# A change to a kernel

A Trainium2 kernel in raw Bass. Each change is traced through the code before it is run; then its result is given, and at the end why.

## The inputs

From the reference program:

~~~python
kernel_name = 'mk_adj_resnorm_d1_adj_r2_ecdd06'
_drawn_inputs = setup_inputs
def setup_inputs(seed: int=0):
    np.random.seed(seed)
    _w = jnp.asarray
    def _rec_inputs():
        import jax
        import jax.numpy as jnp
        _gk = jax.random.key(seed)
        x = 7.22e-05 + 1 * jax.random.normal(jax.random.fold_in(_gk, 1), (4096, 512), jnp.float32)
        _w = (1.0 + jnp.arange(4096, dtype=jnp.float32)) ** (-0.5)
        _w = _w / _w.mean()
        _pij = jnp.clip(0.000488281 * _w[:, None] * _w[None, :], 0.0, 1.0)
        _a = jax.random.uniform(jax.random.fold_in(_gk, 2), (4096, 4096)) < _pij
        _af = _a.astype(jnp.float32)
        adj = _af
        return (x, adj)
    x, adj = _rec_inputs()
    def _L0_gnn_setup():
        import jax, jax.numpy as jnp
        import numpy as np
        N = 4096
        D = 512
        key = jax.random.key(seed)
        ks = jax.random.split(key, 13)
        w_scale = 1.0 / np.sqrt(D)
        inp = {'query': jax.random.normal(ks[0], (N, D), dtype=jnp.float32), 'key': jax.random.normal(ks[1], (N, D), dtype=jnp.float32), 'value': jax.random.normal(ks[2], (N, D), dtype=jnp.float32), 'adj_matrix': jax.random.randint(ks[3], (N, N), 0, 2).astype(jnp.float32), 'Wq': jax.random.normal(ks[4], (D, D), dtype=jnp.float32) * w_scale, 'bq': jax.random.normal(ks[5], (D,), dtype=jnp.float32) * 0.01, 'Wk': jax.random.normal(ks[6], (D, D), dtype=jnp.float32) * w_scale, 'bk': jax.random.normal(ks[7], (D,), dtype=jnp.float32) * 0.01, 'Wv': jax.random.normal(ks[8], (D, D), dtype=jnp.float32) * w_scale, 'bv': jax.random.normal(ks[9], (D,), dtype=jnp.float32) * 0.01, 'Wm': jax.random.normal(ks[10], (D, D), dtype=jnp.float32) * w_scale, 'bm': jax.random.normal(ks[11], (D,), dtype=jnp.float32) * 0.01}
        return inp
    _L0_gnn_all = _L0_gnn_setup()
    _L0_gnn_in = {k: v for k, v in _L0_gnn_all.items() if k in ('key', 'value', 'Wq', 'bq', 'Wk', 'bk', 'Wv', 'bv', 'Wm', 'bm')}
    del _L0_gnn_all
    return {'x': x, 'adj': adj, 'L0_gnn_key': _L0_gnn_in['key'], 'L0_gnn_value': _L0_gnn_in['value'], 'L0_gnn_Wq': _L0_gnn_in['Wq'], 'L0_gnn_bq': _L0_gnn_in['bq'], 'L0_gnn_Wk': _L0_gnn_in['Wk'], 'L0_gnn_bk': _L0_gnn_in['bk'], 'L0_gnn_Wv': _L0_gnn_in['Wv'], 'L0_gnn_bv': _L0_gnn_in['bv'], 'L0_gnn_Wm': _L0_gnn_in['Wm'], 'L0_gnn_bm': _L0_gnn_in['bm']}
def setup_inputs(seed=0):
    import zlib
    import numpy as np
    out = dict(_drawn_inputs(seed))
    spreads = {}
    factors = {'L0_gnn_bq': 61.364, 'L0_gnn_bk': 64.0, 'L0_gnn_bv': 6.99, 'L0_gnn_bm': 6.509}
    for name, (base, spread) in spreads.items():
        noise = np.random.default_rng([zlib.crc32(name.encode()), seed]).standard_normal(out[name].shape)
        drawn = base * np.exp(spread * noise) if base else spread * noise
        out[name] = jnp.asarray(drawn.astype(out[name].dtype))
    for name, factor in factors.items():
        out[name] = (out[name] * factor).astype(out[name].dtype)
    return out
~~~

## The kernel

This version passes the check below. Parts that the changes do not touch are left out, as marked.

~~~python
from contextlib import ExitStack, contextmanager
import concourse.bass as bass
from concourse import mybir
F32 = mybir.dt.float32
BF16 = mybir.dt.bfloat16
I32 = mybir.dt.int32
ALU = mybir.AluOpType
ACT = mybir.ActivationFunctionType
AX_X = mybir.AxisListType.X
P = 128
N = 4096
D = 512
DC = D // P
T = N // P
HT = T // 2
G8 = P // HT
GK = N // G8
CH = 3
SLOTS = CH * P
GS = SLOTS // G8
SPC = P // G8
MAXR = -(-GK // GS)
NB = N // 512
HALVES = 2 * T
KV = 3
INV_SCALE = 1.0 / float(N) ** 0.5
MASKED = -1e9
TINY = 1e-5
C_ID = 0
C_DESC = C_ID + P
C_GRP = C_DESC + GK
C_SEL = C_GRP + P
C_BK = C_SEL + HT
C_BA = C_BK + 1
C_THR = C_BA + T
C_NEG = C_THR + MAXR - 1
C_EPS = C_NEG + 1
C_CUT = C_EPS + 1
C_B = C_CUT + T
C_ALL = C_B + 3 * DC
@contextmanager
def strided(eng, start, stop, step):
    with eng.Fori(0, (stop - start) // step) as m:
        yield m * step + start
def build(nc, adj_tiles, adj_cols, kv_rows, value, x, xT, wq, wk, wv, wmT, bm, consts, out):
    with ExitStack() as ctx:
        def sb(name, shape, dt=F32):
            return ctx.enter_context(nc.sbuf_tensor(name, shape, dt))
        def sem(name):
            return ctx.enter_context(nc.semaphore(name))
        bank = [ctx.enter_context(nc.psum_tensor(f"bank{i}", [P, 512], F32)) for i in range(8)]
        cst = sb("cst", [P, C_ALL])
        ident = cst[:, C_ID:C_ID + P]
        descending = cst[:, C_DESC:C_DESC + GK]
        group_mask = cst[:, C_GRP:C_GRP + P].rearrange("p (g s) -> p g s", g=G8)
        cut_select = cst[0:3 * T, C_CUT:C_CUT + T]
        tile_select = cst[:, C_SEL:C_SEL + HT]
        qT = sb("qT", [P, DC, N])
        G = sb("G", [P, DC, D])
        beta = sb("beta", [P, D])
        vsum = sb("vsum", [P, D])
        ones = sb("ones", [P, P])
        left = sb("left", [P, 2, GK])
        c_cols = sb("c_cols", [P, T])
        c_cuts = sb("c_cuts", [P, 3, T])
        c_cut = sb("c_cut", [P, T], BF16)
        c_rows = sb("c_rows", [3 * T, P], BF16)
        ones_bf = sb("ones_bf", [3 * T, P], BF16)
        slots = sb("slots", [P, 2, GS])
        index = sb("index", [P, T, 2 * CH], I32)
        neg_max = sb("neg_max", [P, T])
# ... lines 72 to 74 left out
        O = sb("O", [P, T, D])
# ... lines 76 to 81 left out
        kv = sb("kv", [P, KV, CH, 2 * D])
# ... lines 83 to 87 left out
        beta_row = kv_flat[0:1, 4096:4096 + D]
        bm_row = kv_flat[0:1, 4608:4608 + D]
        adj_g = sb("adj_g", [P, KV, CH, P])
        keyT = sb("keyT", [P, CH, D])
        v_acc = keyT[:, 0:2, :].rearrange("p c d -> p (c d)")
        c_part = keyT[:, 2, :]
        work = sb("work", [P, 2064])
        prodT = work[:, 0:2 * SLOTS].rearrange("p (b s) -> p b s", b=2)
        probT = work[:, 2 * SLOTS:4 * SLOTS].rearrange("p (b s) -> p b s", b=2)
        score = work[:, 4 * SLOTS:5 * SLOTS]
        M = work[:, 0:DC * D].rearrange("p (a d) -> p a d", a=DC)
        u_col = work[:, 2048:2052]
        w_col = work[:, 2052:2056]
        kappa = work[:, 2056:2057]
        c_tile = sb("c_tile", [P, 2, P], BF16)
        one_hot = c_tile[:, :, :].rearrange("p b r -> p (b r)")
        index_now = sb("index_now", [P, KV, 2 * CH], I32)
        chunk_max = sb("chunk_max", [P, 2])
        new_max = sb("new_max", [P, 2])
        alpha = sb("alpha", [P, 2])
        p_rest = sb("p_rest", [P, 2])
        p_sum = sb("p_sum", [P, 2])
        l_add = sb("l_add", [P, 2])
        spread = sb("spread", [P, CH, G8, SPC])
        x_buf = [kv_flat[:, i * 512:(i + 1) * 512] for i in range(4)]
        on_buf = [kv_flat[:, 3072 + i * 512:3072 + (i + 1) * 512] for i in range(2)]
        onT_buf = [kv_flat[:, 4096 + i * 512:4096 + (i + 1) * 512].rearrange("p (a r) -> p a r", a=DC)
# ... lines 115 to 128 left out
        filled = sem("filled")
# ... lines 130 to 141 left out
        c_sb = sem("c_sb")
        left_sb = sem("left_sb")
        lead_sb = sem("lead_sb")
        lead_ps = sem("lead_ps")
        kv_zeroed = sem("kv_zeroed")
        rounds_ready = sem("rounds_ready")
        took = sem("took")
        cuts_sb = sem("cuts_sb")
        spread_sb = sem("spread_sb")
        spread_ps = sem("spread_ps")
        index_ready = sem("index_ready")
        index_copied = sem("index_copied")
        gathered = [sem(f"gathered{i}") for i in range(KV)]
        keyT_ps = sem("keyT_ps")
        keyT_sb = sem("keyT_sb")
        c_ready = sem("c_ready")
        score_ps = sem("score_ps")
        prodT_sb = sem("prodT_sb")
        prod_ps = sem("prod_ps")
        abs_sb = sem("abs_sb")
        tiny_sb = sem("tiny_sb")
        masked = sem("masked")
# ... lines 164 to 173 left out
        pv_ps = sem("pv_ps")
# ... lines 175 to 189 left out
        rstd_sb = sem("rstd_sb")
        fin_sb = sem("fin_sb")
        stored = [sem(f"stored{i}") for i in range(2)]
        FILLS = 5
        TAKES = 4 * GS // 8
        x_tiles = x.rearrange("(r t) d -> t r d", t=T)
        out_tiles = out.rearrange("(r t) d -> t r d", t=T)
        v_rows = value.rearrange("(b p k) d -> b p (k d)", p=P, k=2)
        def one(ap, i):
            return ap[bass.ds(i, 1)].rearrange("a p n -> p (a n)")
        def cols(ap, start, n):
            return ap[:, bass.ds(start, n)]
        def wait_apart(eng, s, value):
            eng.wait_ge(s, value)
            eng.sem_inc(passed, 1)
        def tile_steps(eng, step):
            step(0, 0, 0, True, False, False)
            step(1, 0, 1, True, True, False)
            with eng.Fori(0, (T - 2) // 6) as m:
                for j in range(6):
                    step(m * 6 + (2 + j), m * 2 + (2 + j) // KV, 2 + j, True, True, True)
            step(T, T // KV, T % 6, False, True, True)
            step(T + 1, (T + 1) // KV, (T + 1) % 6, False, False, True)
        @contextmanager
        def more_rounds(eng):
            eng.wait_ge(rounds_ready, 1)
            n = eng.value_load(rounds_i[0:1, 0:1], min_val=0, max_val=MAXR - 1)
            with eng.If(n > 0):
                with eng.Fori(0, n) as m:
                    yield m + 1
        IN_BUF = [len(range(b, T, KV)) for b in range(KV)]
# ... lines 221 to 227 left out
            def load_values(b, i):
                sp.wait_ge(v_added, b + 1)
                sp.dma_start(v_buf[i], one(v_rows, b)).then_inc(v_in[i], 16)
            def load_xT(nb, j):
                sp.wait_ge(c_ps, nb + 1)
                sp.dma_start(xT_buf[j], xT[bass.ds(nb, 1)].rearrange("a p d n -> p (a d) n")
                             ).then_inc(xT_in[j], 16)
# ... lines 235 to 254 left out
            def store(t, s):
                sp.wait_ge(fin_sb, t + 1)
                sp.dma_start(one(out_tiles, t), fin_buf[s % 2]).then_inc(stored[s % 2], 16)
# ... lines 258 to 266 left out
        def _(pool):
            nc.gpsimd.memset(v_acc, 0.0).then_inc(v_added, 2)
            def add_values(start, stop):
                with strided(pool, start, stop, 2) as b:
                    for j in range(2):
                        pool.wait_ge(v_in[j], b * 8 + 16)
                        pool.wait_ge(v_added, b + (j + 2))
                        nc.gpsimd.tensor_tensor(v_acc, v_acc, v_buf[j], ALU.add).then_inc(v_added, 1)
            add_values(0, 6)
            pool.wait_ge(prep_ps, 2 * DC + 5)
            pool.wait_ge(prep_sb, 2 * DC + 5)
            nc.gpsimd.memset(kv_flat, 0.0).then_inc(kv_zeroed, 1)
            add_values(6, 2 * NB)
            pool.wait_ge(kv_zeroed, 1)
            def gather(r, t, b, wait):
                n = r * T + t
                if wait:
                    wait_apart(pool, prodT_sb, n - (KV - 1))
                nc.gpsimd.tensor_copy(index_now[:, b, :], index[:, bass.ds(t, 1), :].rearrange("p a c -> p (a c)")
                                      ).then_inc(index_copied, 1)
                wait_apart(pool, index_copied, n + 1)
                for c in range(CH):
                    pool.indirect_dma_start(
                        adj_g[:, b, c, :], None, adj_cols,
                        bass.IndirectOffsetOnAxis(index_now[:, b, CH + c:CH + c + 1], 0),
                    ).then_inc(gathered[b], 16)
                if wait:
                    wait_apart(pool, pv_ps, n - (KV - 1))
                for c in range(CH):
                    pool.indirect_dma_start(
                        kv[:, b, c, :], None, kv_rows,
                        bass.IndirectOffsetOnAxis(index_now[:, b, c:c + 1], 0),
                        bounds_check=N - 1, oob_is_err=False,
                    ).then_inc(gathered[b], 16)
            def gather_round(r):
                wait_apart(pool, index_ready, r * (4 * CH) + 2 * CH)
                for t in range(KV + 2):
                    gather(r, t, t % KV, t >= KV)
# ... lines 305 to 307 left out
                for t in range(HT - 2, HT + 1):
                    if t == HT:
                        wait_apart(pool, index_ready, r * (4 * CH) + 4 * CH)
                    gather(r, t, t % KV, True)
                with strided(pool, HT + 1, T, KV) as t:
# ... lines 313 to 323 left out
        def _(pe):
# ... lines 325 to 358 left out
            def project(nb, j, a):
                if a == 0:
                    pe.wait_ge(xT_in[j], nb * 8 + (16 - 8 * j))
                pe.wait_ge(q_sb, nb * DC + (a + 1))
                for d in range(DC):
                    mm = nc.tensor.matmul(bank[2 + a % 2][:, :], M[:, d, a * P:(a + 1) * P],
                                          xT_buf[j][:, d, :], start=(d == 0), stop=(d == DC - 1))
                mm.then_inc(q_ps, 1)
            def project_c(nb, j):
                pe.wait_ge(c_part_sb, nb * DC + DC)
                pe.wait_ge(c_sb, nb + 1)
                for k in range(4):
                    mm = nc.tensor.matmul(bank[4 + j][:, k:k + 1], c_part[:, k * P:(k + 1) * P], ones[:, 0:1],
                                          start=True, stop=True)
                mm.then_inc(c_ps, 1)
# ... lines 374 to 392 left out
            def block_step(nb, j, h):
                for a in range(DC):
                    project(nb - 1, 1 - j, a)
                    scan(nb, h, 2 * a)
                    scan(nb, h, 2 * a + 1)
                project_c(nb - 1, 1 - j)
# ... lines 399 to 403 left out
            def spread_slots(r, h):
                for c in range(CH):
                    pe.wait_ge(spread_sb, r * (2 * CH) + (h * CH + c + 1))
                    nc.tensor.matmul(bank[6 + h][:, c * HT:(c + 1) * HT],
                                     spread[:, c, :, :].rearrange("p g s -> p (g s)"), tile_select,
                                     start=True, stop=True).then_inc(spread_ps, 1)
# ... lines 410 to 413 left out
            project_c(NB - 1, 1)
            pe.wait_ge(v_added, 2 + 2 * NB)
            pe.wait_ge(lead_sb, 5)
            for k in range(2):
                mm = nc.tensor.matmul(bank[0][:, :], ones[:, :], v_acc[:, k * D:(k + 1) * D],
                                      start=(k == 0), stop=(k == 1))
            mm.then_inc(lead_ps, 1)
            nc.tensor.matmul(bank[1][0:1, 0:P], small[:, 42:43], ident, start=True, stop=True).then_inc(lead_ps, 1)
            pe.wait_ge(q_sb, NB * DC + 2)
            pe.wait_ge(c_sb, NB + 2)
            pe.wait_ge(cuts_sb, 6)
            nc.tensor.transpose(bank[2][0:3 * T, 0:P], c_cuts[:, :, :].rearrange("p c t -> p (c t)"), ident
                                ).then_inc(lead_ps, 1)
            spread_slots(0, 1)
            def attend(r):
                wait_apart(pe, index_ready, r * (4 * CH) + 4 * CH)
                def step(t, third, s, new, mid, old):
                    n, p = r * T + t, s % 2
                    def keys(c):
                        if not (s < 1 and c < 2):
                            pe.wait_ge(keyT_sb, n * CH + (c - 1))
                        ps = bank[4 + (s * CH + c) % 2]
                        for a in range(DC):
                            mm = nc.tensor.transpose(ps[:, a * P:(a + 1) * P], kv[:, s % KV, c, a * P:(a + 1) * P],
                                                     ident)
                        mm.then_inc(keyT_ps, 1)
                    def scores(c):
                        pe.wait_ge(keyT_sb, n * CH + (c + 1))
                        ps = bank[6 + p][:, c * P:(c + 1) * P]
                        for a in range(DC):
                            mm = nc.tensor.matmul(ps, keyT[:, c, a * P:(a + 1) * P], cols(qT[:, a, :], t * P, P),
                                                  start=False, stop=(a == DC - 1), skip_group_check=True)
                        return mm
                    def values(c):
                        return nc.tensor.matmul(bank[2 + p][:, :], probT[:, p, c * P:(c + 1) * P],
                                                kv[:, (s - 2) % KV, c, D:2 * D], start=(c == 0), stop=(c == CH - 1))
                    if old:
                        pe.wait_ge(probT_sb, n - 1)
                        if s >= 4:
                            pe.wait_ge(o_sb, n - 3)
                        for c in range(CH - 1):
                            values(c)
                    if mid:
                        pe.wait_ge(prodT_sb, n)
                        if s >= 2:
                            pe.wait_ge(masked, n - 1)
                        for c in range(CH):
                            mm = nc.tensor.transpose(bank[0][:, c * P:(c + 1) * P],
                                                     prodT[:, 1 - p, c * P:(c + 1) * P], ident)
                        mm.then_inc(prod_ps, 1)
                    if old:
                        values(CH - 1).then_inc(pv_ps, 1)
                    if new:
                        pe.wait_ge(gathered[s % KV], (r * IN_BUF[s % KV] + (third + 1)) * (32 * CH))
                        keys(0)
                        keys(1)
                    if new:
                        pe.wait_ge(c_ready, n + 1)
                        if s >= 2:
                            pe.wait_ge(prodT_sb, n - 1)
                        nc.tensor.matmul(bank[6 + p][:, 0:SLOTS], ones_bf[:, :],
                                         c_tile[0:3 * T, p, :].unsqueeze(1).broadcast_to([3 * T, CH, P]),
                                         start=True, stop=False, skip_group_check=True)
                        scores(0)
                        keys(2)
                        scores(1)
                    if mid:
                        pe.wait_ge(weight_sb, n)
                        if s >= 2:
                            pe.wait_ge(probT_sb, n - 1)
                        for c in range(CH):
                            mm = nc.tensor.transpose(bank[1][:, c * P:(c + 1) * P], score[:, c * P:(c + 1) * P], ident)
                        mm.then_inc(probT_ps, 1)
                    if new:
                        scores(2).then_inc(score_ps, 1)
                tile_steps(pe, step)
            attend(0)
            with more_rounds(pe) as r:
                spread_slots(r, 0)
                spread_slots(r, 1)
                attend(r)
            def out_step(t, s, new, old):
                if new:
                    pe.wait_ge(on_sb, t + 1)
                    if s >= 2:
                        pe.wait_ge(onT_sb, t - 1)
                    for a in range(DC):
                        mm = nc.tensor.transpose(bank[4 + s % 2][:, a * P:(a + 1) * P],
                                                 on_buf[s % 2][:, a * P:(a + 1) * P], ident)
                    mm.then_inc(onT_ps, 1)
                if old:
                    pe.wait_ge(onT_sb, t)
                    if s >= 3:
                        pe.wait_ge(y_sb, t - 2)
                    for a in range(DC):
                        mm = nc.tensor.matmul(bank[6 + s % 2][:, :], onT_buf[(s - 1) % 2][:, a, :], G[:, a, :],
                                              start=(a == 0), stop=(a == DC - 1))
                    mm.then_inc(y_ps, 1)
            for t in range(4):
                out_step(t, t, True, t >= 1)
# ... lines 514 to 518 left out
        def _(act):
            act.sem_inc(q_sb, 2)
            act.sem_inc(c_sb, 2)
            act.wait_ge(prep_sb, DC + 3)
            with strided(act, 0, NB, 2) as nb:
                for j in range(2):
                    for a in range(DC):
                        act.wait_ge(q_ps, nb * DC + (DC * j + a + 1))
                        nc.scalar.activation(cols(qT[:, a, :], nb * 512 + 512 * j, 512), bank[2 + a % 2][:, :],
                                             ACT.Identity, bias=u_col[:, a:a + 1]).then_inc(q_sb, 1)
                    act.wait_ge(c_ps, nb + (j + 3))
                    nc.scalar.activation(cols(c_cols, nb * 4 + 4 * j, 4), bank[4 + j][:, 0:4],
                                         ACT.Identity, bias=kappa).then_inc(c_sb, 1)
            def attend(r, first):
                def size_of_scores(n):
                    act.wait_ge(prod_ps, n)
                    nc.scalar.activation(score, bank[0][:, 0:SLOTS], ACT.Abs).then_inc(abs_sb, 1)
                def step(t, third, s, new, mid, old):
                    n, p = r * T + t, s % 2
                    def copy_keys(c):
                        act.wait_ge(keyT_ps, n * CH + (c + 1))
                        if s >= 1:
                            act.wait_ge(score_ps, n)
                        nc.scalar.activation(keyT[:, c, :], bank[4 + (s * CH + c) % 2][:, :], ACT.Copy
                                             ).then_inc(keyT_sb, 1)
                    if mid:
                        size_of_scores(n)
                    if new:
                        copy_keys(0)
                        copy_keys(1)
                    if mid:
                        q = 1 - p
                        act.wait_ge(new_max_sb, n)
                        if not first:
                            nc.scalar.activation(alpha[:, q:q + 1], cols(neg_max, t - 1, 1), ACT.Exp,
                                                 bias=new_max[:, q:q + 1], scale=-1.0).then_inc(alpha_sb, 1)
                        nc.scalar.activation(p_rest[:, q:q + 1], cst[:, C_NEG:C_NEG + 1], ACT.Exp,
                                             bias=new_max[:, q:q + 1]).then_inc(exp_sb, 1)
                        nc.scalar.activation(score, score, ACT.Exp, bias=new_max[:, q:q + 1],
                                             accum_out=p_sum[:, q:q + 1]).then_inc(exp_sb, 1)
                    if new:
                        copy_keys(2)
                    if mid:
                        act.wait_ge(probT_ps, n)
                        if s >= 3:
                            act.wait_ge(pv_ps, n - 2)
                        nc.scalar.activation(probT[:, q, :], bank[1][:, 0:SLOTS], ACT.Copy).then_inc(probT_sb, 1)
                tile_steps(act, step)
            attend(0, True)
            with more_rounds(act) as r:
                attend(r, False)
            act.wait_ge(rest_sb, 1)
            nc.scalar.activation(p_all, neg_max[:, :], ACT.Exp, bias=cst[:, C_NEG:C_NEG + 1]).then_inc(end_exp, 1)
            def out_step(t, s, new, old):
                if new:
                    act.wait_ge(onT_ps, t + 1)
                    if s >= 2:
                        act.wait_ge(y_ps, t - 1)
                    nc.scalar.activation(onT_buf[s % 2].rearrange("p a r -> p (a r)"), bank[4 + s % 2][:, :], ACT.Copy
                                         ).then_inc(onT_sb, 1)
                if old:
                    act.wait_ge(mean_sb, t - 1)
                    nc.scalar.activation(std[:, s % 2:s % 2 + 1], mean_var[:, s % 2, 1:2], ACT.Sqrt,
                                         bias=cst[:, C_EPS:C_EPS + 1]).then_inc(std_sb, 1)
            for t in range(4):
                out_step(t, t, True, t >= 2)
# ... lines 585 to 590 left out
        def _(dve):
            dve.sem_inc(joined_sb, 4)
            dve.sem_inc(stored[0], 16)
            dve.sem_inc(stored[1], 16)
            nc.vector.memset(ones[:, :], 1.0).then_inc(filled, 1)
            nc.vector.memset(ones_bf[:, :], 1.0).then_inc(filled, 1)
            nc.vector.memset(one_hot, 0.0).then_inc(filled, 1)
            dve.wait_ge(filled, 3)
            nc.vector.memset(one_hot[:, 127:128], 1.0).then_inc(filled, 1)
            dve.wait_ge(cst_in, 16)
            nc.vector.tensor_tensor(small[:, 0:DC], cst[:, C_B:C_B + DC], cst[:, C_B + DC:C_B + 2 * DC], ALU.mult
                                    ).then_inc(filled, 1)
            def join(k, i):
                dve.wait_ge(adj_in[i], (k - i) * 4 + 16)
                dve.wait_ge(joined_used, k + 1)
                nc.vector.tensor_scalar(joined[i % 2], adj_buf[i], 0.0, None, ALU.not_equal
                                        ).then_inc(joined_sb, 1)
            def project_c(nb, j):
                dve.wait_ge(xT_in[j], nb * 8 + (16 - 8 * j))
                dve.wait_ge(prep_sb, DC + 3)
                dve.wait_ge(c_ps, nb + 2)
                for d in range(DC):
                    if d == 0:
                        nc.vector.tensor_scalar(c_part, xT_buf[j][:, d, :], w_col[:, d:d + 1], None, ALU.mult
                                                ).then_inc(c_part_sb, 1)
                    else:
                        dve.wait_ge(c_part_sb, nb * DC + d)
                        nc.vector.scalar_tensor_tensor(c_part, xT_buf[j][:, d, :], w_col[:, d:d + 1], c_part,
                                                       ALU.mult, ALU.add).then_inc(c_part_sb, 1)
            def join_block(nb, j):
                for i in range(8):
                    join(nb * 8 + i, i % 4)
                    if i == 4:
                        project_c(nb - 1, 1 - j)
# ... lines 625 to 651 left out
            def number_joined(h):
                dve.wait_ge(joined_used, (h + 1) * (HALVES // 2) + 2)
                nc.vector.scalar_tensor_tensor(left[:, h, :], bank[h][:, :], 0.0, descending, ALU.is_gt, ALU.mult
                                               ).then_inc(lead_sb, 1)
                dve.wait_ge(lead_sb, 2 * h + 1)
                nc.vector.tensor_scalar(bank[h][:, :], left[:, h, :], 0.0, 0.0, ALU.is_gt, ALU.add,
                                        accum_out=small[:, 40 + h:41 + h]).then_inc(lead_sb, 1)
                dve.wait_ge(lead_sb, 2 * h + 2)
            def take(r, h):
                for i in range(0, GS, 8):
                    k = h * (TAKES // 2) + i // 4
                    if k:
                        wait_apart(dve, took, r * TAKES + k)
                    nc.vector.max(slots[:, h, i:i + 8], left[:, h, :]).then_inc(took, 1)
                    wait_apart(dve, took, r * TAKES + (k + 1))
                    nc.vector.match_replace(left[:, h, :], slots[:, h, i:i + 8], left[:, h, :], 0.0
                                            ).then_inc(took, 1)
                for c in range(CH):
                    nc.vector.tensor_tensor(spread[:, c, :, :], group_mask,
                                            slots[:, h, c * SPC:(c + 1) * SPC].unsqueeze(1)
                                            .broadcast_to([P, G8, SPC]), ALU.mult).then_inc(spread_sb, 1)
            def index_slots(r, h):
                dve.wait_ge(spread_ps, r * (2 * CH) + (h + 1) * CH)
                tiles = slice(h * HT, (h + 1) * HT)
                for c in range(CH):
                    v = bank[6 + h][:, c * HT:(c + 1) * HT]
                    nc.vector.tensor_scalar(index[:, tiles, c], v, -float(G8), cst[:, C_BK:C_BK + 1],
                                            ALU.mult, ALU.add).then_inc(index_ready, 1)
                    nc.vector.scalar_tensor_tensor(index[:, tiles, CH + c], v, -float(G8 * T),
                                                   cst[:, C_BA + h * HT:C_BA + (h + 1) * HT],
                                                   ALU.mult, ALU.add).then_inc(index_ready, 1)
            for nb in range(2, NB // 2):
                join_block(nb, nb % 2)
# ... lines 685 to 691 left out
            number_joined(1)
            nc.vector.tensor_tensor(small[:, 42:43], small[:, 40:41], small[:, 41:42], ALU.max).then_inc(lead_sb, 1)
            take(0, 1)
            dve.wait_ge(c_sb, NB + 2)
            for k in range(2):
                rest = c_cuts[:, 2, :] if k else c_cols[:, :]
                if k:
                    dve.wait_ge(cuts_sb, 3)
                nc.vector.tensor_copy(c_cut[:, :], rest).then_inc(cuts_sb, 1)
                dve.wait_ge(cuts_sb, 3 * k + 1)
                nc.vector.tensor_copy(c_cuts[:, k, :], c_cut[:, :]).then_inc(cuts_sb, 1)
                dve.wait_ge(cuts_sb, 3 * k + 2)
                nc.vector.tensor_tensor(c_cuts[:, 2, :], rest, c_cuts[:, k, :], ALU.subtract).then_inc(cuts_sb, 1)
            dve.wait_ge(lead_ps, 1)
            nc.vector.tensor_copy(vsum[:, :], bank[0][:, :]).then_inc(lead_sb, 1)
            dve.wait_ge(lead_ps, 2)
            nc.vector.tensor_reduce(small[0:1, 43:44], bank[1][0:1, 0:P], AX_X, ALU.max).then_inc(lead_sb, 1)
            dve.wait_ge(lead_ps, 3)
            nc.vector.tensor_copy(c_rows[:, :], bank[2][0:3 * T, 0:P]).then_inc(lead_sb, 1)
            index_slots(0, 1)
            dve.wait_ge(lead_sb, 8)
            nc.vector.tensor_scalar(small[0:1, 44:44 + MAXR - 1], cst[0:1, C_THR:C_THR + MAXR - 1], small[0:1, 43:44],
                                    0.0, ALU.is_lt, ALU.add, accum_out=small[0:1, 60:61]).then_inc(lead_sb, 1)
            dve.wait_ge(lead_sb, 9)
            nc.vector.tensor_copy(rounds_i[:, :], small[0:1, 60:61]).then_inc(rounds_ready, 1)
            def attend(r, first):
                def step(t, third, s, new, mid, old):
                    n, p = r * T + t, s % 2
                    if new:
                        nc.vector.tensor_scalar(c_tile[0:3 * T, p, :], c_rows[:, :], cols(cut_select, t, 1), None,
                                                ALU.mult).then_inc(c_ready, 1)
                    if mid:
                        q = 1 - p
                        dve.wait_ge(prod_ps, n)
                        prod = bank[0][:, 0:SLOTS]
                        dve.wait_ge(abs_sb, n)
                        nc.vector.tensor_scalar(score, score, TINY, MASKED, ALU.is_lt, ALU.mult
                                                ).then_inc(tiny_sb, 1)
                        dve.wait_ge(tiny_sb, n)
                        nc.vector.tensor_tensor(score, score, prod, ALU.add).then_inc(masked, 1)
                        dve.wait_ge(masked, n)
                        nc.vector.tensor_reduce(chunk_max[:, q:q + 1], score, AX_X, ALU.max, negate=True
                                                ).then_inc(max_sb, 1)
                        dve.wait_ge(max_sb, n)
                        if first:
                            nc.vector.tensor_scalar(new_max[:, q:q + 1], chunk_max[:, q:q + 1], -MASKED, None,
                                                    ALU.min).then_inc(new_max_sb, 1)
                        else:
                            nc.vector.tensor_tensor(new_max[:, q:q + 1], chunk_max[:, q:q + 1],
                                                    cols(neg_max, t - 1, 1), ALU.min).then_inc(new_max_sb, 1)
                    if old:
                        dve.wait_ge(pv_ps, n - 1)
                        acc = O[:, bass.ds(t - 2, 1), :].rearrange("p a d -> p (a d)")
                        if first:
                            nc.vector.tensor_copy(acc, bank[2 + p][:, :]).then_inc(o_sb, 1)
                        else:
                            nc.vector.scalar_tensor_tensor(acc, acc, alpha[:, p:p + 1], bank[2 + p][:, :],
                                                           ALU.mult, ALU.add).then_inc(o_sb, 1)
                    if mid:
                        dve.wait_ge(exp_sb, n * 2)
                        nc.vector.tensor_scalar(score, score, p_rest[:, q:q + 1], None, ALU.subtract
                                                ).then_inc(weight_sb, 1)
                        l = cols(denom, t - 1, 1)
                        nc.vector.scalar_tensor_tensor(l if first else l_add[:, q:q + 1], p_rest[:, q:q + 1],
                                                       -float(SLOTS), p_sum[:, q:q + 1], ALU.mult, ALU.add
                                                       ).then_inc(denom_sb if first else sum_sb, 1)
                        if not first:
                            dve.wait_ge(alpha_sb, n - T)
                            dve.wait_ge(sum_sb, n - T)
                            nc.vector.scalar_tensor_tensor(l, l, alpha[:, q:q + 1], l_add[:, q:q + 1],
                                                           ALU.mult, ALU.add).then_inc(denom_sb, 1)
                        nc.vector.tensor_copy(cols(neg_max, t - 1, 1), new_max[:, q:q + 1]).then_inc(state_sb, 1)
                    if new:
                        dve.wait_ge(score_ps, n + 1)
                        nc.vector.tensor_tensor(prodT[:, p, :], bank[6 + p][:, 0:SLOTS],
                                                adj_g[:, s % KV, :, :].rearrange("p c r -> p (c r)"), ALU.mult
                                                ).then_inc(prodT_sb, 1)
                tile_steps(dve, step)
                dve.wait_ge(o_sb, r * T + T)
                dve.wait_ge(denom_sb, r * T + T)
                dve.wait_ge(state_sb, r * T + T)
# ... lines 773 to 785 left out
            dve.wait_ge(end_l, 2)
            def out_step(t, s, new, mid, old):
                if new:
                    if s >= 2:
# ... lines 790 to 820 left out
def layout(adj, key, value, x, Wq, Wk, Wv, Wm, bq, bk, bv, bm):
    import numpy as np
    a = adj.reshape(P, T, GK, 2, G8 // 2)
    const = np.zeros((P, C_ALL), np.float32)
# ... lines 825 to 831 left out
    const[:, C_THR:C_THR + MAXR - 1] = [GS * q for q in range(1, MAXR)]
    const[:, C_NEG] = MASKED
    const[:, C_EPS] = 1e-5
    const[:3 * T, C_CUT:C_CUT + T] = np.tile(np.eye(T), (3, 1))
    for i, b in enumerate((bq, bk, bv)):
        const[:, C_B + i * DC:C_B + (i + 1) * DC] = b.reshape(DC, P).T
    return {
# ... lines 839 to 849 left out
def kernel(x, adj, L0_gnn_key, L0_gnn_value, L0_gnn_Wq, L0_gnn_bq, L0_gnn_Wk, L0_gnn_bk, L0_gnn_Wv, L0_gnn_bv,
# ... lines 851 to 858 left out
    args = {n: nc.dram_tensor(n, a.shape, mybir.dt.from_np(a.dtype), kind="ExternalInput").ap()
            for n, a in arrays.items()}
    out = nc.dram_tensor("out", (N, D), F32, kind="ExternalOutput").ap()
# ... lines 862 to 865 left out
~~~

## The check

Each version is built for the chip and then run in the instruction-level simulator with its race detector on. The run must end, and the outputs must be finite and agree with the reference within bounds. A version can fail by a data race, a semaphore race, a deadlock, NaN or inf, wrong values, a read of memory that it has not written, or a refusal by the build. The simulator fills memory that was never written with NaN and refuses most reads of bytes that still belong to an earlier tile.

## Change 1, to the kernel above

~~~diff
--- before.py
+++ after.py
@@ -35,8 +35,7 @@
 C_THR = C_BA + T
 C_NEG = C_THR + MAXR - 1
 C_EPS = C_NEG + 1
-C_CUT = C_EPS + 1
-C_B = C_CUT + T
+C_B = C_EPS + 1
 C_ALL = C_B + 3 * DC
 @contextmanager
 def strided(eng, start, stop, step):
@@ -53,7 +52,6 @@
         ident = cst[:, C_ID:C_ID + P]
         descending = cst[:, C_DESC:C_DESC + GK]
         group_mask = cst[:, C_GRP:C_GRP + P].rearrange("p (g s) -> p g s", g=G8)
-        cut_select = cst[0:3 * T, C_CUT:C_CUT + T]
         tile_select = cst[:, C_SEL:C_SEL + HT]
         qT = sb("qT", [P, DC, N])
         G = sb("G", [P, DC, D])
@@ -62,10 +60,6 @@
         ones = sb("ones", [P, P])
         left = sb("left", [P, 2, GK])
         c_cols = sb("c_cols", [P, T])
-        c_cuts = sb("c_cuts", [P, 3, T])
-        c_cut = sb("c_cut", [P, T], BF16)
-        c_rows = sb("c_rows", [3 * T, P], BF16)
-        ones_bf = sb("ones_bf", [3 * T, P], BF16)
         slots = sb("slots", [P, 2, GS])
         index = sb("index", [P, T, 2 * CH], I32)
         neg_max = sb("neg_max", [P, T])
@@ -88,19 +82,22 @@
         beta_row = kv_flat[0:1, 4096:4096 + D]
         bm_row = kv_flat[0:1, 4608:4608 + D]
         adj_g = sb("adj_g", [P, KV, CH, P])
-        keyT = sb("keyT", [P, CH, D])
-        v_acc = keyT[:, 0:2, :].rearrange("p c d -> p (c d)")
-        c_part = keyT[:, 2, :]
+        keyT = sb("keyT", [P, DC, SLOTS])
+        keyT_flat = keyT[:, :, :].rearrange("p a s -> p (a s)")
+        v_acc = keyT_flat[:, 0:2 * D]
+        c_part = keyT_flat[:, 2 * D:3 * D]
         work = sb("work", [P, 2064])
-        prodT = work[:, 0:2 * SLOTS].rearrange("p (b s) -> p b s", b=2)
-        probT = work[:, 2 * SLOTS:4 * SLOTS].rearrange("p (b s) -> p b s", b=2)
-        score = work[:, 4 * SLOTS:5 * SLOTS]
+        probT = work[:, 0:2 * SLOTS].rearrange("p (b s) -> p b s", b=2)
+        score = work[:, 2 * SLOTS:3 * SLOTS]
+        size = work[:, 3 * SLOTS:4 * SLOTS]
+        q_tile = work[:, 4 * SLOTS:4 * SLOTS + D].rearrange("p (a r) -> p a r", a=DC)
         M = work[:, 0:DC * D].rearrange("p (a d) -> p a d", a=DC)
         u_col = work[:, 2048:2052]
         w_col = work[:, 2052:2056]
         kappa = work[:, 2056:2057]
-        c_tile = sb("c_tile", [P, 2, P], BF16)
-        one_hot = c_tile[:, :, :].rearrange("p b r -> p (b r)")
+        adjT = sb("adjT", [P, SLOTS])
+        spread = adjT[:, :].rearrange("p (c g s) -> p c g s", c=CH, g=G8)
+        one_hot = sb("one_hot", [P, 2 * P], BF16)[:, :]
         index_now = sb("index_now", [P, KV, 2 * CH], I32)
         chunk_max = sb("chunk_max", [P, 2])
         new_max = sb("new_max", [P, 2])
@@ -108,7 +105,6 @@
         p_rest = sb("p_rest", [P, 2])
         p_sum = sb("p_sum", [P, 2])
         l_add = sb("l_add", [P, 2])
-        spread = sb("spread", [P, CH, G8, SPC])
         x_buf = [kv_flat[:, i * 512:(i + 1) * 512] for i in range(4)]
         on_buf = [kv_flat[:, 3072 + i * 512:3072 + (i + 1) * 512] for i in range(2)]
         onT_buf = [kv_flat[:, 4096 + i * 512:4096 + (i + 1) * 512].rearrange("p (a r) -> p a r", a=DC)
@@ -146,18 +142,19 @@
         kv_zeroed = sem("kv_zeroed")
         rounds_ready = sem("rounds_ready")
         took = sem("took")
-        cuts_sb = sem("cuts_sb")
         spread_sb = sem("spread_sb")
         spread_ps = sem("spread_ps")
         index_ready = sem("index_ready")
         index_copied = sem("index_copied")
+        adj_gathered = [sem(f"adj_gathered{i}") for i in range(KV)]
         gathered = [sem(f"gathered{i}") for i in range(KV)]
+        adjT_ps = sem("adjT_ps")
+        adjT_sb = sem("adjT_sb")
+        q_tile_sb = sem("q_tile_sb")
         keyT_ps = sem("keyT_ps")
         keyT_sb = sem("keyT_sb")
-        c_ready = sem("c_ready")
         score_ps = sem("score_ps")
-        prodT_sb = sem("prodT_sb")
-        prod_ps = sem("prod_ps")
+        prod_sb = sem("prod_sb")
         abs_sb = sem("abs_sb")
         tiny_sb = sem("tiny_sb")
         masked = sem("masked")
@@ -190,7 +187,7 @@
         rstd_sb = sem("rstd_sb")
         fin_sb = sem("fin_sb")
         stored = [sem(f"stored{i}") for i in range(2)]
-        FILLS = 5
+        FILLS = 4
         TAKES = 4 * GS // 8
         x_tiles = x.rearrange("(r t) d -> t r d", t=T)
         out_tiles = out.rearrange("(r t) d -> t r d", t=T)
@@ -281,7 +278,7 @@
             def gather(r, t, b, wait):
                 n = r * T + t
                 if wait:
-                    wait_apart(pool, prodT_sb, n - (KV - 1))
+                    wait_apart(pool, keyT_ps, n * CH - (KV - 1) * CH)
                 nc.gpsimd.tensor_copy(index_now[:, b, :], index[:, bass.ds(t, 1), :].rearrange("p a c -> p (a c)")
                                       ).then_inc(index_copied, 1)
                 wait_apart(pool, index_copied, n + 1)
@@ -289,7 +286,7 @@
                     pool.indirect_dma_start(
                         adj_g[:, b, c, :], None, adj_cols,
                         bass.IndirectOffsetOnAxis(index_now[:, b, CH + c:CH + c + 1], 0),
-                    ).then_inc(gathered[b], 16)
+                    ).then_inc(adj_gathered[b], 16)
                 if wait:
                     wait_apart(pool, pv_ps, n - (KV - 1))
                 for c in range(CH):
@@ -421,9 +418,6 @@
             nc.tensor.matmul(bank[1][0:1, 0:P], small[:, 42:43], ident, start=True, stop=True).then_inc(lead_ps, 1)
             pe.wait_ge(q_sb, NB * DC + 2)
             pe.wait_ge(c_sb, NB + 2)
-            pe.wait_ge(cuts_sb, 6)
-            nc.tensor.transpose(bank[2][0:3 * T, 0:P], c_cuts[:, :, :].rearrange("p c t -> p (c t)"), ident
-                                ).then_inc(lead_ps, 1)
             spread_slots(0, 1)
             def attend(r):
                 wait_apart(pe, index_ready, r * (4 * CH) + 4 * CH)
@@ -437,46 +431,33 @@
                             mm = nc.tensor.transpose(ps[:, a * P:(a + 1) * P], kv[:, s % KV, c, a * P:(a + 1) * P],
                                                      ident)
                         mm.then_inc(keyT_ps, 1)
-                    def scores(c):
-                        pe.wait_ge(keyT_sb, n * CH + (c + 1))
-                        ps = bank[6 + p][:, c * P:(c + 1) * P]
+                    def scores(c, stop):
+                        pe.wait_ge(keyT_sb, n * CH + stop)
                         for a in range(DC):
-                            mm = nc.tensor.matmul(ps, keyT[:, c, a * P:(a + 1) * P], cols(qT[:, a, :], t * P, P),
-                                                  start=False, stop=(a == DC - 1), skip_group_check=True)
+                            mm = nc.tensor.matmul(bank[6 + p][:, c * P:stop * P], q_tile[:, a, :],
+                                                  keyT[:, a, c * P:stop * P], start=(a == 0), stop=(a == DC - 1))
                         return mm
-                    def values(c):
-                        return nc.tensor.matmul(bank[2 + p][:, :], probT[:, p, c * P:(c + 1) * P],
-                                                kv[:, (s - 2) % KV, c, D:2 * D], start=(c == 0), stop=(c == CH - 1))
                     if old:
                         pe.wait_ge(probT_sb, n - 1)
                         if s >= 4:
                             pe.wait_ge(o_sb, n - 3)
-                        for c in range(CH - 1):
-                            values(c)
-                    if mid:
-                        pe.wait_ge(prodT_sb, n)
-                        if s >= 2:
-                            pe.wait_ge(masked, n - 1)
                         for c in range(CH):
-                            mm = nc.tensor.transpose(bank[0][:, c * P:(c + 1) * P],
-                                                     prodT[:, 1 - p, c * P:(c + 1) * P], ident)
-                        mm.then_inc(prod_ps, 1)
-                    if old:
-                        values(CH - 1).then_inc(pv_ps, 1)
+                            mm = nc.tensor.matmul(bank[2 + p][:, :], probT[:, p, c * P:(c + 1) * P],
+                                                  kv[:, (s - 2) % KV, c, D:2 * D], start=(c == 0), stop=(c == CH - 1))
+                        mm.then_inc(pv_ps, 1)
                     if new:
-                        pe.wait_ge(gathered[s % KV], (r * IN_BUF[s % KV] + (third + 1)) * (32 * CH))
-                        keys(0)
-                        keys(1)
-                    if new:
-                        pe.wait_ge(c_ready, n + 1)
-                        if s >= 2:
-                            pe.wait_ge(prodT_sb, n - 1)
-                        nc.tensor.matmul(bank[6 + p][:, 0:SLOTS], ones_bf[:, :],
-                                         c_tile[0:3 * T, p, :].unsqueeze(1).broadcast_to([3 * T, CH, P]),
-                                         start=True, stop=False, skip_group_check=True)
-                        scores(0)
-                        keys(2)
-                        scores(1)
+                        items = r * IN_BUF[s % KV] + (third + 1)
+                        pe.wait_ge(adj_gathered[s % KV], items * (16 * CH))
+                        if s >= 1:
+                            pe.wait_ge(adjT_sb, n)
+                        for c in range(CH):
+                            mm = nc.tensor.transpose(bank[0][:, c * P:(c + 1) * P], adj_g[:, s % KV, c, :], ident)
+                        mm.then_inc(adjT_ps, 1)
+                        pe.wait_ge(gathered[s % KV], items * (16 * CH))
+                        for c in range(CH):
+                            keys(c)
+                        pe.wait_ge(q_tile_sb, n + 1)
+                        scores(0, CH - 1)
                     if mid:
                         pe.wait_ge(weight_sb, n)
                         if s >= 2:
@@ -485,7 +466,7 @@
                             mm = nc.tensor.transpose(bank[1][:, c * P:(c + 1) * P], score[:, c * P:(c + 1) * P], ident)
                         mm.then_inc(probT_ps, 1)
                     if new:
-                        scores(2).then_inc(score_ps, 1)
+                        scores(CH - 1, CH).then_inc(score_ps, 1)
                 tile_steps(pe, step)
             attend(0)
             with more_rounds(pe) as r:
@@ -530,22 +511,15 @@
                     nc.scalar.activation(cols(c_cols, nb * 4 + 4 * j, 4), bank[4 + j][:, 0:4],
                                          ACT.Identity, bias=kappa).then_inc(c_sb, 1)
             def attend(r, first):
-                def size_of_scores(n):
-                    act.wait_ge(prod_ps, n)
-                    nc.scalar.activation(score, bank[0][:, 0:SLOTS], ACT.Abs).then_inc(abs_sb, 1)
                 def step(t, third, s, new, mid, old):
                     n, p = r * T + t, s % 2
-                    def copy_keys(c):
-                        act.wait_ge(keyT_ps, n * CH + (c + 1))
+                    if mid:
+                        act.wait_ge(prod_sb, n)
+                        nc.scalar.activation(size, score, ACT.Abs).then_inc(abs_sb, 1)
+                    if new:
                         if s >= 1:
                             act.wait_ge(score_ps, n)
-                        nc.scalar.activation(keyT[:, c, :], bank[4 + (s * CH + c) % 2][:, :], ACT.Copy
-                                             ).then_inc(keyT_sb, 1)
-                    if mid:
-                        size_of_scores(n)
-                    if new:
-                        copy_keys(0)
-                        copy_keys(1)
+                        nc.scalar.activation(q_tile, qT[:, :, bass.ds(t * P, P)], ACT.Copy).then_inc(q_tile_sb, 1)
                     if mid:
                         q = 1 - p
                         act.wait_ge(new_max_sb, n)
@@ -557,7 +531,11 @@
                         nc.scalar.activation(score, score, ACT.Exp, bias=new_max[:, q:q + 1],
                                              accum_out=p_sum[:, q:q + 1]).then_inc(exp_sb, 1)
                     if new:
-                        copy_keys(2)
+                        for c in range(CH):
+                            act.wait_ge(keyT_ps, n * CH + (c + 1))
+                            nc.scalar.activation(keyT[:, :, c * P:(c + 1) * P],
+                                                 bank[4 + (s * CH + c) % 2][:, :].rearrange("p (a k) -> p a k", a=DC),
+                                                 ACT.Copy).then_inc(keyT_sb, 1)
                     if mid:
                         act.wait_ge(probT_ps, n)
                         if s >= 3:
@@ -593,9 +571,8 @@
             dve.sem_inc(stored[0], 16)
             dve.sem_inc(stored[1], 16)
             nc.vector.memset(ones[:, :], 1.0).then_inc(filled, 1)
-            nc.vector.memset(ones_bf[:, :], 1.0).then_inc(filled, 1)
             nc.vector.memset(one_hot, 0.0).then_inc(filled, 1)
-            dve.wait_ge(filled, 3)
+            dve.wait_ge(filled, 2)
             nc.vector.memset(one_hot[:, 127:128], 1.0).then_inc(filled, 1)
             dve.wait_ge(cst_in, 16)
             nc.vector.tensor_tensor(small[:, 0:DC], cst[:, C_B:C_B + DC], cst[:, C_B + DC:C_B + 2 * DC], ALU.mult
@@ -692,43 +669,30 @@
             number_joined(1)
             nc.vector.tensor_tensor(small[:, 42:43], small[:, 40:41], small[:, 41:42], ALU.max).then_inc(lead_sb, 1)
             take(0, 1)
-            dve.wait_ge(c_sb, NB + 2)
-            for k in range(2):
-                rest = c_cuts[:, 2, :] if k else c_cols[:, :]
-                if k:
-                    dve.wait_ge(cuts_sb, 3)
-                nc.vector.tensor_copy(c_cut[:, :], rest).then_inc(cuts_sb, 1)
-                dve.wait_ge(cuts_sb, 3 * k + 1)
-                nc.vector.tensor_copy(c_cuts[:, k, :], c_cut[:, :]).then_inc(cuts_sb, 1)
-                dve.wait_ge(cuts_sb, 3 * k + 2)
-                nc.vector.tensor_tensor(c_cuts[:, 2, :], rest, c_cuts[:, k, :], ALU.subtract).then_inc(cuts_sb, 1)
             dve.wait_ge(lead_ps, 1)
             nc.vector.tensor_copy(vsum[:, :], bank[0][:, :]).then_inc(lead_sb, 1)
             dve.wait_ge(lead_ps, 2)
             nc.vector.tensor_reduce(small[0:1, 43:44], bank[1][0:1, 0:P], AX_X, ALU.max).then_inc(lead_sb, 1)
-            dve.wait_ge(lead_ps, 3)
-            nc.vector.tensor_copy(c_rows[:, :], bank[2][0:3 * T, 0:P]).then_inc(lead_sb, 1)
             index_slots(0, 1)
-            dve.wait_ge(lead_sb, 8)
+            dve.wait_ge(lead_sb, 7)
             nc.vector.tensor_scalar(small[0:1, 44:44 + MAXR - 1], cst[0:1, C_THR:C_THR + MAXR - 1], small[0:1, 43:44],
                                     0.0, ALU.is_lt, ALU.add, accum_out=small[0:1, 60:61]).then_inc(lead_sb, 1)
-            dve.wait_ge(lead_sb, 9)
+            dve.wait_ge(lead_sb, 8)
             nc.vector.tensor_copy(rounds_i[:, :], small[0:1, 60:61]).then_inc(rounds_ready, 1)
+            dve.wait_ge(c_sb, NB + 2)
             def attend(r, first):
                 def step(t, third, s, new, mid, old):
                     n, p = r * T + t, s % 2
-                    if new:
-                        nc.vector.tensor_scalar(c_tile[0:3 * T, p, :], c_rows[:, :], cols(cut_select, t, 1), None,
-                                                ALU.mult).then_inc(c_ready, 1)
                     if mid:
                         q = 1 - p
-                        dve.wait_ge(prod_ps, n)
-                        prod = bank[0][:, 0:SLOTS]
+                        dve.wait_ge(score_ps, n)
+                        dve.wait_ge(adjT_sb, n)
+                        nc.vector.scalar_tensor_tensor(score, bank[6 + q][:, 0:SLOTS], cols(c_cols, t - 1, 1),
+                                                       adjT[:, :], ALU.add, ALU.mult).then_inc(prod_sb, 1)
                         dve.wait_ge(abs_sb, n)
-                        nc.vector.tensor_scalar(score, score, TINY, MASKED, ALU.is_lt, ALU.mult
-                                                ).then_inc(tiny_sb, 1)
+                        nc.vector.tensor_scalar(size, size, TINY, MASKED, ALU.is_lt, ALU.mult).then_inc(tiny_sb, 1)
                         dve.wait_ge(tiny_sb, n)
-                        nc.vector.tensor_tensor(score, score, prod, ALU.add).then_inc(masked, 1)
+                        nc.vector.tensor_tensor(score, score, size, ALU.add).then_inc(masked, 1)
                         dve.wait_ge(masked, n)
                         nc.vector.tensor_reduce(chunk_max[:, q:q + 1], score, AX_X, ALU.max, negate=True
                                                 ).then_inc(max_sb, 1)
@@ -739,6 +703,11 @@
                         else:
                             nc.vector.tensor_tensor(new_max[:, q:q + 1], chunk_max[:, q:q + 1],
                                                     cols(neg_max, t - 1, 1), ALU.min).then_inc(new_max_sb, 1)
+                    if new:
+                        dve.wait_ge(adjT_ps, n + 1)
+                        if s >= 1:
+                            dve.wait_ge(prod_sb, n)
+                        nc.vector.tensor_copy(adjT[:, :], bank[0][:, 0:SLOTS]).then_inc(adjT_sb, 1)
                     if old:
                         dve.wait_ge(pv_ps, n - 1)
                         acc = O[:, bass.ds(t - 2, 1), :].rearrange("p a d -> p (a d)")
@@ -761,11 +730,6 @@
                             nc.vector.scalar_tensor_tensor(l, l, alpha[:, q:q + 1], l_add[:, q:q + 1],
                                                            ALU.mult, ALU.add).then_inc(denom_sb, 1)
                         nc.vector.tensor_copy(cols(neg_max, t - 1, 1), new_max[:, q:q + 1]).then_inc(state_sb, 1)
-                    if new:
-                        dve.wait_ge(score_ps, n + 1)
-                        nc.vector.tensor_tensor(prodT[:, p, :], bank[6 + p][:, 0:SLOTS],
-                                                adj_g[:, s % KV, :, :].rearrange("p c r -> p (c r)"), ALU.mult
-                                                ).then_inc(prodT_sb, 1)
                 tile_steps(dve, step)
                 dve.wait_ge(o_sb, r * T + T)
                 dve.wait_ge(denom_sb, r * T + T)
@@ -832,7 +796,6 @@
     const[:, C_THR:C_THR + MAXR - 1] = [GS * q for q in range(1, MAXR)]
     const[:, C_NEG] = MASKED
     const[:, C_EPS] = 1e-5
-    const[:3 * T, C_CUT:C_CUT + T] = np.tile(np.eye(T), (3, 1))
     for i, b in enumerate((bq, bk, bv)):
         const[:, C_B + i * DC:C_B + (i + 1) * DC] = b.reshape(DC, P).T
     return {
~~~

### Trace

1. Hunks in order.
- Constants: `C_CUT` goes and `C_B` moves up. `cut_select`, `c_cuts`, `c_cut`, `c_rows`, `ones_bf` go.
- `keyT` becomes [P, DC, SLOTS], with `v_acc` and `c_part` flat views of it.
- `work` is repartitioned: probT, score, size, q_tile.
- New `adjT`, with `spread` a view of it. `one_hot` gets its own buffer.
- Semaphores: out `cuts_sb`, `c_ready`, `prodT_sb`, `prod_ps`; in `adj_gathered[3]`, `adjT_ps`, `adjT_sb`, `q_tile_sb`, `prod_sb`. FILLS 5→4.
- Pool: the adj gather waits on `keyT_ps` and increments `adj_gathered`.
- PE: adj transposes go into bank 0, scores come out as rows × slots in bank 6+p, and the bank 2 cut transpose goes.
- ACT: Abs into `size`, a `q_tile` copy, key copies placed after Exp.
- DVE: the cuts go, lead_sb thresholds become 7 and 8, `prod` is one scalar_tensor_tensor, an `adjT` copy is added.
- layout: the C_CUT fill goes.

2. Sizes. N=4096, T=32, HT=16, G8=8, SLOTS=384, GS=48, SPC=16. `keyT` keeps 1536 floats; v_acc is 0:1024 and c_part 1024:1536. In `work`: probT 0:768, score 768:1152, size 1152:1536, q_tile 1536:2048. u_col begins at 2048, so nothing overlaps it. `spread` needs 3·8·16=384, exactly adjT. SBUF shrinks. Semaphores grow by three.

3. Preamble counts. Fills are ones, one_hot zero, one_hot column 127 and small: 4, equal to FILLS; the wait of 2 covers the two memsets. lead_sb: number_joined twice gives 4, the max 5, vsum 6, reduce 7. `dve.wait_ge(lead_sb, 7)` then 8 match. lead_ps reaches 2, and the only printed waits are 1 and 2. `c_sb` starts at 2 and gains 8, so `wait_ge(c_sb, NB + 2)` = 10 is met, before DVE reads c_cols.

4. Does anything reach a reused bank early? Bank 0 held the vsum sum and bank 1 the max row. PE begins attend at index_ready 12; the last increments come from `index_slots(0, 1)`, issued on DVE after both reads, and the Trainium skill (VectorE/ScalarE queues) gives strict FIFO. Banks 2 to 5 were drained before `q_sb` 34 and `c_sb` 10, both awaited by PE. Banks 6 and 7 are read by index_slots before those index_ready increments. All are ordered.

5. Is M overwritten while PE reads it? ACT's first q_tile write follows its waits for every q_ps and c_ps, and PE's last M read precedes the last q_ps. DVE's score write waits score_ps 1, later still. v_acc and c_part are read by PE before the first `keyT_ps`, which ACT awaits before writing keyT.

6. q_tile reads qT, which ACT itself wrote. Is that read-after-write ordered? Columns 0:128 come from nb=0; PE awaited those q_sb increments and then raised q_ps values ACT awaited. For t=28..31, PE's q_sb 34 wait precedes its keyT_ps increments, which ACT awaited from step 0 on. Closed. Overwrite at step t waits `score_ps, n`, so tile t-1's scores are finished. That same wait precedes the keyT copies.

7. Orientation. Stationary q_tile[:, a, :] is [d, row] and moving keyT[:, a, slots] is [d, slot], so bank 6+p holds [row, slot], accumulated over a=0..3. Key c is transposed into four 128-column blocks [d, slot]; the `p (a k)` view drops them into keyT[:, :, cP:(c+1)P]. adj_g [slot, row] transposed gives [row, slot]. Row bias: c_cols[:, t] is per row of tile t, and mid uses column t-1 for tile t-1. (score + c)·adj equals the old product transposed.
`scores(0, 2)` writes columns 0:256 and closes its group; `scores(2, 3)` then starts on 256:384 of the same bank. The Trainium skill (PSUM) says first_mm clears bits, not data, so the finished columns survive.

8. Operands: the scalar_tensor_tensor has one PSUM input, one SBUF input and a [P,1] scalar. ACT reads one PSUM view [P,4,128] into a matching strided view. Moving width is 256 at most. All legal.

9. Gathers. Tile t reuses adj_g buffer t%3 after keyT_ps ≥ (n-2)·3, all keys of tile t-3. PE's adj transposes of that tile precede those keys. PE had also awaited both `adj_gathered` and `gathered` for t-3, so index_now is free too and no two tiles' increments mix in one semaphore. Counts: three DMAs of 16 are 48 per tile; for t=8 (m=1, j=0) third=2, items=3, wait 144, buffer 2 holding t=2,5,8. For t=31, third is 10 and items 11, with 11 in buffer 1 (1,4,...,31). Correct.

10. Is score bank 6+q overwritten before DVE reads it? The old `prodT_sb` wait is gone. At step t+1 PE first waits adjT_sb n+1, the copy of tile t, which DVE issues after `wait_ge(prod_sb, n)`, the read of tile t-1. So bank 6+q is free. Bank 0 is guarded by adjT_sb n.
adjT itself: copy t waits prod_sb n, and prod waits adjT_sb n. For t=0 the contents are `spread`; the copy waits adjT_ps 1, behind PE's spread matmuls.

11. score and size. Prod at step t overwrites score whose tile t-2 was transposed by PE in step t-1, before `scores(CH-1, CH)` raised score_ps n; PE's MATMULs complete in order. ACT Abs waits prod_sb n, behind DVE's read of size for the previous tile (masked n-1 was awaited by DVE). DVE adds size after abs_sb and tiny_sb. Exp waits new_max_sb. weight waits exp_sb 2n.

12. A cycle? Step 0: PE adj transposes, keys 0 and 1; ACT q_tile, copy 0; keys(2) needs keyT_sb 1; copies 1 and 2; scores; score_ps 1. DVE copies adjT on adjT_ps 1. Step 1: DVE prod → ACT Abs (then q_tile) → DVE max → ACT Exp, then key copies; DVE adjT copy needs adjT_ps 2, issued by PE before keys; then weight on exp_sb 2; PE transposes score, ACT probT. At middle step t=8, PE old needs probT_sb 7, from ACT's step 7; DVE old needs pv_ps 7, from PE's start of step 8. Keys wait on copies, copies on Exp, Exp on DVE's maximum, which needs score_ps 8, adjT_sb 8 and ACT's abs_sb 8. No loop.
Steps 32 and 33: mid needs score_ps 32, then only old. It drains.

13. Skipped s-guards. s=2,3 in later m skip o_sb; PE's weight_sb n-1 in step t-1 follows DVE's O copy for tile t-4. s=2 skips pv_ps n-2; probT_ps n comes after those matmuls on PE. In a further round, s=0 skips adjT_sb; weight_sb 31 in step 31 already followed the adjT copy of tile 31.
`take(r, ·)` writes spread over adjT after the last prod, which DVE knows through abs_sb.

14. The rest of DVE's round loop, gather_round, scan, out_step, load_block, kernel and layout are partly left out; nothing is assumed there beyond the diff's own edits.

15. Weighing: no fault emerged. The riskiest access is PE's unguarded scores write to bank 6+p, closed by `pe.wait_ge(adjT_sb, n)` with `dve.wait_ge(prod_sb, n)` ahead of the copy. The forecast is a pass.

Verdict before the run: it passes the check (chance of passing: 88 in 100).

### Result

The version passed the check.

## Why change 1 passed

A near version failed with a data race:

~~~text
RaceCondition: Single-core race (core 0)
WRITE(index_now) without proper synchronization with prior op READ(index_now) that updates gathered0 to 16, but this WRITE only waited on gathered0 >= 0.
Prior Instruction I-450 :  PL DMACopy out=[dt.float32@kv_set:[[9216, 128], [1, 1024]]] in=[dt.float32@kv_rows_set:[[1024, 4096], [1, 1024]], dt.int32@index_now_set:[[18, 128], [1, 1]], R[Pool_val_4095_448]] queue=qPoolDynamic mode=Copy oob_is_err=False cce_op=AluOpType.bypass single_packet=False ant_dge_precooked=False  update:S[gathered0]+=16
[cut]
~~~

From that version to this one:

~~~diff
--- before.py
+++ after.py
@@ -279,5 +279,5 @@
                 n = r * T + t
                 if wait:
-                    wait_apart(pool, adjT_ps, n - (KV - 1))
+                    wait_apart(pool, keyT_ps, n * CH - (KV - 1) * CH)
                 nc.gpsimd.tensor_copy(index_now[:, b, :], index[:, bass.ds(t, 1), :].rearrange("p a c -> p (a c)")
                                       ).then_inc(index_copied, 1)
~~~

The easiest break is reuse of `index_now[:, b, :]`. Its columns `CH` to `2 * CH - 1` feed three adj gathers and columns 0 to `CH - 1` feed three kv gathers. The change gives the two sets separate semaphores, so a wait covering only the adj set leaves the kv set open.

The near version used `wait_apart(pool, adjT_ps, n - (KV - 1))`. For tile 3 that is `adjT_ps` 1. PE raises it after waiting on `adj_gathered` alone, before `pe.wait_ge(gathered[s % KV], items * (16 * CH))`. The message fits: I-450 takes its row numbers from column 0 of `index_now`, writes kv buffer 0, takes `gathered0` to 16, and the write had `gathered0 >= 0`. The writer is likely tile 3's `tensor_copy`; the message gives no id for it.

The passing line, `wait_apart(pool, keyT_ps, n * CH - (KV - 1) * CH)`, is 3 at tile 3. `keyT_ps` reaches 3 only after all key transposes of tile 0, which follow PE's waits for both 48s. All six DMAs have then finished. The old kernel had this through `prodT_sb`, behind one wait for 96.

The rule comes from the message: a rewrite must be ordered after the DMA that reads the bytes. The DMA page states that only the full increment proves completion.

The trace in hindsight. The forecast was right. Step 9 decided it: it ties reuse to `keyT_ps` at (n-2)·3 and notes that PE "had also awaited both `adj_gathered` and `gathered`", so `index_now` is free. The near version's failure lies exactly there, while step 15 ranked the scores write to bank 6+p as the riskiest access. A sentence is false: step 8's "Moving width is 256 at most" holds for the score matmuls, but the value matmuls move `kv[:, (s - 2) % KV, c, D:2 * D]`, which is 512 columns. That still fits one bank, so the step's conclusion stands. Recounted: `lead_sb` 7 and 8, `q_sb` 34, `c_sb` 10, wait 144 for tile 8, and 11 tiles in buffer 1 all agree. The pass settles, for the simulator, the absence of a cycle in step 12 and the guards that step 13 finds skipped within round 0. Nothing printed shows that the run took a further round, so that part of step 13 rests on the trace; the chip is not run. Step 14 marks the left-out lines without guessing at them.

To carry over. When one gather semaphore is split in two, check that the wait guarding reuse of the shared index tile still implies completion of both sets of DMAs, by finding which semaphores its producer awaited first.
